# A change to a kernel

A Trainium2 kernel in Tile for eight cores. Each change is traced through the code before it is run; then its result is given, and at the end why.

## The inputs

From the reference program:

~~~python
kernel_name = 'mk_flamingo_gated_d1_seqx_r2_c312c7'
~~~

The reference program's inputs, by name, type and shape, before any split over the cores:

~~~text
x: bfloat16 [16, 224, 512]
ctx_1024: bfloat16 [16, 750, 512]
g_xattn: bfloat16 [1]
g_ffn: bfloat16 [1]
L0_xattn_Wq: bfloat16 [512, 512]
L0_xattn_Wk: bfloat16 [512, 512]
L0_xattn_Wv: bfloat16 [512, 512]
L0_xattn_Wo: bfloat16 [512, 512]
L0_ffn_w1: bfloat16 [8, 512, 2048]
L0_ffn_b1: bfloat16 [8, 2048]
L0_ffn_w2: bfloat16 [8, 2048, 512]
L0_ffn_b2: bfloat16 [8, 512]
~~~

## The kernel

This version passes the check below.

~~~python
import contextlib
import concourse.bass as bass
import concourse.tile as tile
from concourse import mybir
from concourse.masks import make_identity
from concourse.replica_groups import get_cc_xor_peer_info
BF = mybir.dt.bfloat16
F32 = mybir.dt.float32
AF = mybir.ActivationFunctionType
OP = mybir.AluOpType
ET = mybir.EngineType
D, H, DH, FF = 512, 16, 32, 2048
NB, T, S = 2, 224, 750
NT = 2
M = (128, 96)
KC, NKC = 125, 6
CYC = 0.5128
def input_shard_spec():
    e = ("core_a", "core_b", "hbm")
    return {
        "x": (e, None, None),
        "ctx_1024": (e, None, None),
        "L0_ffn_w1": (e, None, None),
        "L0_ffn_b1": (e, None),
        "L0_ffn_w2": (e, None, None),
        "L0_ffn_b2": (e, None),
    }
F0DMA = True
LOADS = "c0 wk0 x00 wk1 x01 c1 wq wv c3 cl x10 x11 wo b1 ga g b"
BEFORE = {}
ORDER = """
warm ident k000 ld_a00 st_a00 k010 ke000 k030 rs_a00 ke010 ld_a01 st_a01 k020 ke030 xn_a00 k011 rs_a01 ke020 tp_a00
xn_a01 ke011 k021 te_a00 tp_a01 ke021 k001 te_a01 k031 ke001 q00 ke031 q02 qe00 s000:348 qe02 q01 sig0001 v01 qe01
sig0000 s001 ve01 v03 sig0010 sig0011 q03 ve03 s002 qe03 ld_a10 v00 sig0020 cl st_a10 ld_a11 sig0021 s010 st_a11
rs_a10 v13 sig0101 ve00 rs_a11 sig0100 s011 xn_a10 v15 sig0110 xn_a11 te_a10 ve13 te_a11 ld0 sig0111 s012 b1e ve15
k131 sig0120 k110 ke131 sig0121 s020 ke110 tg k111 sig0201 b2t ld1 q10 sig0200 ke111 s021 qe10 v05 sig0211 sig0210
s022 ve05 k101 sig0220 ld2 q11 sig0221 ke101 s030 qe11 v02 sig0300 sig0301 s031 ve02 v04 sig0310 ld3 sig0311 k100 ve04
s032 ke100 pv00 sig0321 pv01 sig0320 pve00 s100 pve01 pv02 sig1000 pv03 sig1001 pve02 s101 pve03 k120 sig1010 q12
sig1011 ke120 s102 qe12 o00 sig1020 sig1021 s110 oe00 o01 sig1101 st_f00 sig1100 v14 oe01 rs_f00 s111 ve14 v10 sig1111
st_f01 sig1110 k121 ve10 rs_f01 s112 xn_f00 v11 sig1120 xn_f01 x1b00 te_f00 ke121 te_f01 sig1121 s120 ve11 v12 enter
sig1200 x1b01 sig1201 k130 ve12 s121 ke130 q13 sig1211 f02 qe13 sig1210 s122 fe02 f05 sig1221 sig1220 f04 fe05 s130
fe04 f00 sig1300 sig1301 f07 fe00 s131 fe07 f01 sig1310 sig1311 f03 fe01 s132 fe03 pv12 sig1320 pv10 sig1321 pve12
pv11 pve10 ge1 pv13 pve11 ge2 f06 pve13 ge0 o10 fe06 o11 oe10 ge3 st_f10 yB0 yB1 oe11 rs_f10 yB2 yB3 st_f11 yA0 yeB
rs_f11 yA1 xn_f10 sendB xn_f11 x1b10 tp_f10 yA2 te_f10 x1b11 tp_f11 yA3 te_f11 f16 yeA sendA f11 fe16 f13 fe11 f12
fe13 f14 fe12 f17 fe14 f10 fe17 f15 fe10 yE0 fe15 yE1 yE2 yE3 yG0 yeE yG1 sendE yG2 yG3 yF0 yeG yF1 sendG yF2 yF3 yC0
yeF yC1 yC2 sendF yC3 yD0 yeC yD1 yD2 yD3 yeD sendC sendD
"""
class Plan:
    def __init__(self):
        self.emit = {}
    def add(self, name, eng, dur, emit, **scheduling):
        self.emit[name] = emit
def kernel(tc: tile.TileContext, ins: dict, outs: list) -> None:
    nc = tc.nc
    out = outs[0]
    x_in, ctx_in = ins["x"], ins["ctx_1024"]
    wq, wk, wv, wo = (ins["L0_xattn_W" + c] for c in "qkvo")
    w1_in, b1_in, w2_in, b2_in = (ins["L0_ffn_" + c] for c in ("w1", "b1", "w2", "b2"))
    ctx_rows = ctx_in.rearrange("b s d -> (b s) d")
    st = contextlib.ExitStack()
    with st:
        sb = st.enter_context(tc.sbuf_pool(name="sb", bufs=1))
        rot = st.enter_context(tc.sbuf_pool(name="rot", bufs=2))
        pp = st.enter_context(tc.sbuf_pool(name="pp", bufs=4))
        gen = st.enter_context(tc.psum_pool(name="gen", bufs=2))
        scp = st.enter_context(tc.psum_pool(name="scp", bufs=3))
        ident = sb.tile([128, 128], BF, name="ident")
        warm = sb.tile([128, 192], BF, name="warm")
        wkT = sb.tile([128, 4, 512], BF, name="wkT")
        wqT = sb.tile([128, 4, 512], BF, name="wqT")
        wvT = sb.tile([128, 4, 512], BF, name="wvT")
        woT = sb.tile([128, 4, 512], BF, name="woT")
        ctxT = sb.tile([128, 4, 1504], BF, name="ctxT")
        ctxL = sb.tile([128, 4, 16], BF, name="ctxL")
        xs = [sb.tile([128, NT, D], BF, name=f"xs{b}") for b in range(NB)]
        w1 = sb.tile([128, 4, FF], BF, name="w1")
        w2 = sb.tile([128, 16, D], BF, name="w2")
        b1r = sb.tile([128, 16], BF, name="b1r")
        b1c = sb.tile([128, 16], F32, name="b1c")
        b2b = sb.tile([128, D], BF, name="b2b")
        b2t = sb.tile([128, D], F32, name="b2t")
        gb = sb.tile([128, 2], BF, name="gb")
        tg = sb.tile([128, 2], F32, name="tg")
        mhalf = sb.tile([128, 2], F32, name="mhalf")
        scr = sb.tile([128, 2], F32, name="scr")
        kT = sb.tile([128, 4, 1500], BF, name="kT")
        V = sb.tile([128, 12, D], BF, name="V")
        qT = [sb.tile([128, 4, T], BF, name=f"qT{b}") for b in range(NB)]
        xnT = [sb.tile([128, 4, T], BF, name=f"xnT{b}") for b in range(NB)]
        x2T = xnT
        oT = [sb.tile([128, 4, T], BF, name=f"oT{b}") for b in range(NB)]
        x1 = [[sb.tile([128, D], F32, name=f"x1_{b}{t}") for t in range(NT)] for b in range(NB)]
        pre = sb.tile([128, 16, T], F32, name="pre", tag="preh")
        hT = [sb.tile([128, 16, T], BF, name="hT0"), None]
        groups = {"f": 1, "h": 2, "q": 4}
        pieces = [("A", 0, "f", 0, 512), ("B", 0, "h", 0, 256), ("C", 0, "q", 0, 128),
                  ("D", 1, "q", 0, 128), ("E", 1, "f", 0, 256), ("F", 1, "f", 256, 512), ("G", 1, "h", 0, 256)]
        first_tok = {"f": 0, "h": 128, "q": 192}
        wide = [sb.tile([128, 8, D], BF, name="wide0"), None]
        half = [sb.tile([128, 8, 256], BF, name=f"half{i}") for i in range(2)]
        narrow = [sb.tile([96, 8, D], BF, name=f"narrow{b}") for b in range(NB)]
        def landing(piece):
            key, b, grp, lo, hi = piece
            if grp != "f":
                return narrow[b][0:64, :, :] if grp == "h" else narrow[b][64:96, :, :]
            return wide[0][:] if b == 0 else half[lo // 256][:]
        mm = nc.tensor.matmul
        P = Plan()
        live = {}
        tr = nc.sync.dma_start_transpose
        def xload(b, t):
            nc.sync.dma_start(out=xs[b][:M[t], t, :], in_=x_in[b, 128 * t:128 * t + M[t], :])
        def ctx(lo, hi):
            return lambda: tr(out=ctxT[:, :, lo:hi], in_=ctx_rows[lo:hi, :])
        def weight(to, src, lo=0, hi=D):
            return lambda: tr(out=to[:, :, lo:hi], in_=src[lo:hi, :])
        loads = dict(
            c0=(448, ctx(0, 448)), c1=(304, ctx(448, 752)), c3=(736, ctx(752, 1488)),
            wk0=(256, weight(wkT, wk, 0, 256)), wk1=(256, weight(wkT, wk, 256, 512)),
            wq=(512, weight(wqT, wq)), wv=(512, weight(wvT, wv)), wo=(512, weight(woT, wo)),
            cl=(16, lambda: tr(out=ctxL[:], in_=ctx_rows[1484:1500, :])),
            x00=(-128, lambda: xload(0, 0)), x01=(-96, lambda: xload(0, 1)), x10=(-128, lambda: xload(1, 0)), x11=(-96, lambda: xload(1, 1)),
            ga=(-20, lambda: nc.sync.dma_start(out=gb[:, 0:1], in_=ins["g_xattn"][:].unsqueeze(0).to_broadcast([128, 1]))),
            g=(-20, lambda: nc.sync.dma_start(out=gb[:, 1:2], in_=ins["g_ffn"][:].unsqueeze(0).to_broadcast([128, 1]))),
            b1=(16, lambda: tr(out=b1r[:], in_=b1_in[:, :].rearrange("a (c p) -> (a c) p", p=128))),
            b=(-128, lambda: nc.sync.dma_start(out=b2b[:], in_=b2_in[:, :].to_broadcast([128, D]))))
        arrive, end, was = {}, 1000, None
        for name in LOADS.split():
            rows, start = loads[name]
            start()
            end += {(1, 1): 280, (0, 1): 190, (1, 0): 105, (0, 0): 190}.get((was, rows > 0), 245)
            end += 3.5 * rows if rows > 0 else -2.85 * rows
            was = int(rows > 0)
            end += 700 if name == "cl" else 0
            arrive[name] = end + 950
        w1v = w1_in[0].rearrange("(c p) f -> p c f", p=128)
        w2v = w2_in[0].rearrange("(c p) d -> p c d", p=128)
        nc.vector.memset(warm[:], 0.0)
        nc.vector.memset(mhalf[:], -0.5)
        nc.scalar.activation(scr[:], mhalf[:], AF.Sigmoid)
        make_identity(nc, ident[:])
        def filler(w):
            cols = live.pop("fill", 0)
            while cols > 32:
                n = min(cols, 192)
                mm(w[:, 0:n], lhsT=warm[:, 0:128], rhs=warm[:, 0:n], start=True, stop=True)
                cols -= n
        def psum(key, shape, dt=F32):
            t = gen.tile(shape, dt, name="g_" + key, tag="gen")
            live[key] = t
            if dt is F32 and len(shape) == 2 and shape[1] == 512:
                filler(t)
            live.pop("fill", 0)
            return t
        def warmup():
            w = psum("warm", [128, 512])
            for _ in range(24):
                mm(w[:, 0:192], lhsT=warm[:, 0:128], rhs=warm[:], start=True, stop=True)
        P.add("warm", "PE", 4200, warmup, prio=0, take={"gen": 1}, give={"gen": 1}, at=600)
        small = {}
        def ln(tag, src, b, t, deps, prio):
            m = M[t]
            def stats():
                s6 = rot.tile([m, 6], F32, name="s6_" + tag, tag="s6")
                mv = sb.tile([m, 2], F32, name="mv_" + tag)
                ve = sb.tile([m, 1], F32, name="ve_" + tag)
                small[tag] = dict(mv=mv, ve=ve)
                nc.vector.bn_stats(out=s6[:], in_=src())
                nc.vector.bn_aggr(out=mv[:], in_=s6[:])
                nc.vector.tensor_scalar(out=ve[:], in0=mv[:, 1:2], scalar1=1e-5, scalar2=None, op0=OP.add)
            P.add("st_" + tag, "DVE", 1000, stats, deps=deps, prio=prio)
            def rstd():
                r = sb.tile([m, 1], F32, name="rs_" + tag)
                small[tag]["rs"] = r
                nc.gpsimd.tensor_tensor(out=r[:], in0=small[tag]["ve"][:], in1=mhalf[:m, 0:1], op=OP.pow)
            P.add("rs_" + tag, "POOL", 505, rstd, deps=["st_" + tag], prio=prio)
            def norm():
                xn = rot.tile([m, D], BF, name="xn_" + tag, tag="xn")
                small[tag]["xn"] = xn
                nc.vector.tensor_scalar(out=xn[:], in0=src(), scalar1=small[tag]["mv"][:, 0:1],
                                        scalar2=small[tag]["rs"][:], op0=OP.subtract, op1=OP.mult)
            P.add("xn_" + tag, "DVE", 456, norm, deps=["rs_" + tag], prio=prio)
        def transposes(tag, dst, t, prio, by_dma):
            m, cols = M[t], slice(128 * t, 128 * t + M[t])
            if by_dma:
                P.add("te_" + tag, "SP", 100, lambda: nc.sync.dma_start_transpose(out=dst[:, :, cols], in_=small[tag]["xn"][:]),
                      deps=["xn_" + tag], prio=prio, lat=2900)
                return
            def pe():
                p = psum("T" + tag, [128, 4, m], BF)
                for k in range(4):
                    nc.tensor.transpose(p[:, k, :], small[tag]["xn"][:, k * 128:(k + 1) * 128], ident[:m, :m])
            P.add("tp_" + tag, "PE", 260, pe, deps=["xn_" + tag, "ident"], prio=prio, take={"gen": 1}, lat=200)
            def ev():
                nc.vector.tensor_copy(out=dst[:, :, cols], in_=live["T" + tag][:])
            P.add("te_" + tag, "DVE", 310, ev, deps=["tp_" + tag], prio=prio, give={"gen": 1})
        P.add("ident", "POOL", 10, lambda: None, prio=0, at=700)
        for n, (wt, wv_, lo) in enumerate(((w1, w1v, 0), (w1, w1v, 1), (w2, w2v, 0), (w2, w2v, 1))):
            def wload(n=n, wt=wt, wv_=wv_, lo=lo):
                cut = (slice(None), slice(None), slice(lo * 1024, lo * 1024 + 1024)) if n < 2 else (slice(None), slice(lo * 8, lo * 8 + 8))
                nc.sync.dma_start(out=wt[cut], in_=wv_[cut])
            P.add(f"ld{n}", "SP", 3180, wload, deps=[], after=["te_a11"] if n == 0 else [f"ld{n - 1}"], lat=2000)
        def gate():
            nc.scalar.activation(tg[:], gb[:], AF.Tanh)
        P.add("tg", "ACT", 300, gate, prio=3, at=arrive["g"])
        P.add("b1e", "DVE", 120, lambda: nc.vector.tensor_copy(out=b1c[:], in_=b1r[:]), prio=1, at=arrive["b1"])
        P.add("b2t", "POOL", 1534, lambda: nc.gpsimd.tensor_scalar(out=b2t[:], in0=b2b[:], scalar1=tg[:, 1:2], scalar2=None, op0=OP.mult),
              deps=["tg"], prio=3, at=arrive["b"])
        P.add("cl", "DVE", 120, lambda: nc.vector.tensor_copy(out=ctxT[:, :, 1488:1500], in_=ctxL[:, :, 4:16]), prio=2, at=arrive["cl"])
        for b in range(NB):
            for t in range(NT):
                tag = f"a{b}{t}"
                src = (lambda b=b, t=t: xs[b][:M[t], t, :])
                dep_at = arrive[f"x{b}{t}"]
                P.add(f"ld_{tag}", "POOL", 1, lambda: None, prio=0, at=dep_at, lat=0)
                ln(tag, src, b, t, [f"ld_{tag}"], 1 if b == 0 else 3)
                transposes(tag, xnT[b], t, 1 if b == 0 else 3.2, b == 1)
            for g in range(4):
                def qpe(b=b, g=g):
                    p = psum(f"q{b}{g}", [128, 512])
                    for k in range(4):
                        mm(p[:, 0:T], lhsT=wqT[:, k, g * 128:(g + 1) * 128], rhs=xnT[b][:, k, :], start=k == 0, stop=k == 3)
                def qev(b=b, g=g):
                    nc.vector.tensor_copy(out=qT[b][:, g, :], in_=live[f"q{b}{g}"][:, 0:T])
                P.add(f"q{b}{g}", "PE", 4 * T * CYC, qpe, deps=[f"te_a{b}{t}" for t in range(NT)],
                      prio=(1.5 if b == 0 else 4.0) + g * 0.2, at=arrive["wq"], take={"gen": 1}, lat=200)
                P.add(f"qe{b}{g}", "DVE", 298, qev, deps=[f"q{b}{g}"], prio=1.5, give={"gen": 1})
                for hf in range(2):
                    lo, hi = ((0, 448), (448, 750)) if b == 0 else ((750, 1125), (1125, 1500))
                    lo, hi = (lo, hi)[hf] if isinstance(lo, tuple) else (lo, hi)
                    early = b == 0
                    def kpe(b=b, g=g, hf=hf, lo=lo, hi=hi, early=early):
                        if early:
                            p = scp.tile([128, 2, 512], F32, name=f"k{b}{g}{hf}", tag="sc")[:, 0, :]
                            filler(p)
                            p = p[:, 0:hi - lo]
                            live[f"k{b}{g}{hf}"] = p
                        else:
                            p = psum(f"k{b}{g}{hf}", [128, hi - lo])
                        for k in range(4):
                            mm(p, lhsT=wkT[:, k, g * 128:(g + 1) * 128], rhs=ctxT[:, k, lo:hi], start=k == 0, stop=k == 3)
                    def kev(b=b, g=g, hf=hf, lo=lo, hi=hi, early=early):
                        src = live[f"k{b}{g}{hf}"]
                        if early:
                            nc.scalar.copy(out=kT[:, g, lo:hi], in_=src)
                        else:
                            nc.vector.tensor_copy(out=kT[:, g, lo:hi], in_=src[:])
                    at = max(arrive["wk0" if g < 2 else "wk1"], arrive[("c0", "c1")[hf] if b == 0 else ("c3", "cl")[hf]])
                    slots = {"sc": 2} if early else {"gen": 1}
                    P.add(f"k{b}{g}{hf}", "PE", 4 * (hi - lo) * (CYC if b or hf else 0.43), kpe, deps=["cl"] if b and hf else [],
                          prio=(1.6 if b == 0 else 4.0) + g * 0.2, at=at, take=slots, lat=200)
                    P.add(f"ke{b}{g}{hf}", "ACT" if early else "DVE", 370 if early else 455, kev, deps=[f"k{b}{g}{hf}"], prio=1.6 if b == 0 else 3, give=slots)
            for c in range(NKC):
                lo = b * S + c * KC
                def vpe(b=b, c=c, lo=lo):
                    p = psum(f"v{b}{c}", [128, D])
                    for k in range(4):
                        mm(p[:KC, :], lhsT=ctxT[:, k, lo:lo + KC], rhs=wvT[:, k, :], start=k == 0, stop=k == 3)
                def vev(b=b, c=c):
                    nc.vector.tensor_copy(out=V[:KC, b * NKC + c, :], in_=live[f"v{b}{c}"][:KC, :])
                P.add(f"v{b}{c}", "PE", 4 * D * CYC, vpe, deps=["cl"] if b else [], prio=2.9 if b == 0 else 4.9,
                      at=max(arrive["wv"], arrive["c1" if b == 0 else "c3"]), take={"gen": 1}, lat=200)
                P.add(f"ve{b}{c}", "DVE", 598, vev, deps=[f"v{b}{c}"], prio=3, give={"gen": 1})
        for b in range(NB):
            for g in range(4):
                for dc in range(3):
                    first = dc == 0
                    def spe(b=b, g=g, dc=dc, first=first):
                        if first:
                            live[f"pt{b}{g}"] = pp.tile([128, 4, NKC, T], BF, name=f"pt{b}{g}", tag="pt")
                        tl = [scp.tile([128, 2, 512], F32, name=f"s{b}{g}{dc}{i}", tag="sc") for i in range(2)]
                        live[f"s{b}{g}{dc}"] = tl
                        for j in range(2):
                            lo = b * S + (dc * 2 + j) * KC
                            for q in range(4):
                                mm(tl[q // 2][:KC, q % 2, j * T:(j + 1) * T],
                                   lhsT=kT[32 * q:32 * q + 32, g, lo:lo + KC], rhs=qT[b][32 * q:32 * q + 32, g, :],
                                   start=True, stop=True, tile_position=(32 * q, 0))
                    deps = [f"qe{b}{g}", f"ke{b}{g}0"] + ([f"ke{b}{g}1"] if dc else [])
                    if b == 0 and dc == 0:
                        deps = [f"qe{b}{g}", f"ke{b}{g}0"]
                    P.add(f"s{b}{g}{dc}", "PE", 230, spe, deps=deps, prio=0.0, lat=200,
                          take={"sc": 4, **({"pt": 1} if first else {})}, mode="row",
                          after=[live["prev_s"]] if "prev_s" in live else [])
                    live["prev_s"] = f"s{b}{g}{dc}"
                    for i in range(2):
                        def sig(b=b, g=g, dc=dc, i=i):
                            nc.scalar.activation(live[f"pt{b}{g}"][:KC, 2 * i:2 * i + 2, 2 * dc:2 * dc + 2, :].rearrange("p h c q -> p h (c q)"),
                                                 live[f"s{b}{g}{dc}"][i][:KC, :, 0:2 * T], AF.Sigmoid, scale=DH ** -0.5)
                        P.add(f"sig{b}{g}{dc}{i}", "ACT", 798, sig, deps=[f"s{b}{g}{dc}"], prio=5 + b, give={"sc": 2})
                def pv(b=b, g=g):
                    p = psum(f"pv{b}{g}", [128, T])
                    for c in range(NKC):
                        for q in range(4):
                            hd = (4 * g + q) * DH
                            mm(p[32 * q:32 * q + 32, :], lhsT=V[:KC, b * NKC + c, hd:hd + DH],
                               rhs=live[f"pt{b}{g}"][:KC, q, c, :], start=c == 0, stop=c == NKC - 1, tile_position=(0, 32 * q))
                def pve(b=b, g=g):
                    nc.vector.tensor_copy(out=oT[b][:, g, :], in_=live[f"pv{b}{g}"][:])
                nxt = 4 * b + g + 1
                P.add(f"pv{b}{g}", "PE", 690, pv, deps=[f"sig{b}{g}{dc}{i}" for dc in range(3) for i in range(2)] + [f"ve{b}{c}" for c in range(NKC)],
                      prio=-1, after=[f"s{nxt // 4}{nxt % 4}1"] if nxt < 8 else [], take={"gen": 1}, give={"pt": 1}, mode="col", lat=200)
                P.add(f"pve{b}{g}", "DVE", 298, pve, deps=[f"pv{b}{g}"], prio=1, give={"gen": 1})
            for t in range(NT):
                m = M[t]
                def ope(b=b, t=t, m=m):
                    p = psum(f"o{b}{t}", [128, D])
                    for g in range(4):
                        mm(p[:m, :], lhsT=oT[b][:, g, 128 * t:128 * t + m], rhs=woT[:, g, :], start=g == 0, stop=g == 3)
                def oev(b=b, t=t, m=m):
                    nc.vector.scalar_tensor_tensor(out=x1[b][t][:m, :], in0=live[f"o{b}{t}"][:m, :], scalar=tg[:m, 0:1],
                                                   in1=xs[b][:m, t, :], op0=OP.mult, op1=OP.add)
                P.add(f"o{b}{t}", "PE", 4 * D * CYC, ope, deps=[f"pve{b}{g}" for g in range(4)] + ["tg"], prio=1.0,
                      at=arrive["wo"], take={"gen": 1}, lat=200)
                P.add(f"oe{b}{t}", "DVE", 663, oev, deps=[f"o{b}{t}"], prio=0.5, give={"gen": 1})
                tag = f"f{b}{t}"
                ln(tag, (lambda b=b, t=t, m=m: x1[b][t][:m, :]), b, t, [f"oe{b}{t}"], 0.6)
                transposes(tag, x2T[b], t, 0.8, F0DMA and b == 0)
                P.add(f"x1b{b}{t}", "POOL", 1217, lambda b=b, t=t, m=m: nc.gpsimd.tensor_tensor(
                    out=x1[b][t][:m, :], in0=x1[b][t][:m, :], in1=b2t[:m, :], op=OP.add), deps=[f"xn_{tag}", "b2t"], prio=5)
            for fp in range(8):
                def f1(b=b, fp=fp):
                    p = psum(f"f{b}{fp}", [128, 2, T])
                    for j in range(2):
                        f = 2 * fp + j
                        for k in range(4):
                            mm(p[:, j, :], lhsT=w1[:, k, f * 128:(f + 1) * 128], rhs=x2T[b][:, k, :], start=k == 0, stop=k == 3)
                P.add(f"f{b}{fp}", "PE", 8 * T * CYC, f1, deps=[f"te_f{b}{t}" for t in range(NT)] + ["ld0" if fp < 4 else "ld1"], prio=5.0 + b + 0.01 * fp, take={"gen": 1}, lat=200)
                if b == 0:
                    def fe(b=b, fp=fp):
                        for j in range(2):
                            f = 2 * fp + j
                            nc.vector.tensor_scalar(out=pre[:, f, :], in0=live[f"f{b}{fp}"][:, j, :], scalar1=b1c[:, f:f + 1], scalar2=None, op0=OP.add)
                    P.add(f"fe{b}{fp}", "DVE", 716, fe, deps=[f"f{b}{fp}", "b1e"], prio=4, give={"gen": 1})
                else:
                    def fe(b=b, fp=fp):
                        if hT[b] is None:
                            hT[b] = sb.tile([128, 16, T], BF, name="hT1", tag="preh")
                        for j in range(2):
                            f = 2 * fp + j
                            nc.scalar.activation(hT[b][:, f, :], live[f"f{b}{fp}"][:, j, :], AF.Gelu_apprx_tanh, bias=b1c[:, f:f + 1])
                    P.add(f"fe{b}{fp}", "ACT", 662, fe, deps=[f"f{b}{fp}", "b1e"], after=["ge3"], prio=7, give={"gen": 1})
            if b == 0:
                for i in range(4):
                    def ge(i=i):
                        nc.scalar.activation(hT[0][:, 4 * i:4 * i + 4, :], pre[:, 4 * i:4 * i + 4, :], AF.Gelu_apprx_tanh)
                    P.add(f"ge{i}", "ACT", 840 + (1300 if i == 0 else 0), ge, deps=[f"fe0{fp}" for fp in (2 * i, 2 * i + 1)], after=["sig1321"], prio=0)
        for c, piece in enumerate(pieces):
            key, b, grp, lo, hi = piece
            w, split = hi - lo, groups[grp]
            n, tok = 128 // split, first_tok[grp]
            for kq in range(4):
                def f2(kq=kq, key=key, b=b, lo=lo, hi=hi, w=w, split=split, n=n, tok=tok):
                    if kq == 0:
                        psum("y" + key, [128, w])
                    p = live["y" + key]
                    for f in range(4 * kq, 4 * kq + 4):
                        for q in range(split):
                            at = dict(tile_position=(0, n * q)) if split > 1 else {}
                            mm(p[n * q:n * q + n, :], lhsT=hT[b][:, f, tok:tok + n], rhs=w2[:, f, D // split * q + lo:D // split * q + hi],
                               start=f == 0, stop=f == 15, **at)
                deps = ["ld2" if kq < 2 else "ld3"]
                deps += [f"ge{i}" for i in range(kq + 1)] if b == 0 else [f"fe1{fp}" for fp in range(2 * kq + 2)]
                after = [f"y{key}{kq - 1}"] if kq else [f"y{BEFORE[key]}3"] if key in BEFORE else []
                P.add(f"y{key}{kq}", "PE", 4 * w * CYC, f2, deps=deps, after=after, prio=7.0 + c - 0.01 * kq,
                      take={"gen": 1} if kq == 0 else None, lat=200 if kq == 3 else 0, mode=None if split == 1 else split)
            def yev(key=key, b=b, lo=lo, hi=hi, split=split, n=n, tok=tok, to=landing(piece)):
                y, t, row = live["y" + key], tok // 128, tok % 128
                w = hi - lo
                for q in range(split):
                    cols = slice(w * q, w * q + w) if split > 1 else slice(0, w)
                    res = x1[b][t][row:row + n, w * q:w * q + w] if split > 1 else x1[b][t][:, lo:hi]
                    nc.vector.scalar_tensor_tensor(out=to[:, 0, cols], in0=y[n * q:n * q + n, :], scalar=tg[n * q:n * q + n, 1:2],
                                                   in1=res, op0=OP.mult, op1=OP.add)
            P.add(f"ye{key}", "DVE", (130 + 1.04 * w) * split, yev, deps=[f"y{key}3", f"x1b{b}{0 if grp == 'f' else 1}"], prio=0.3, give={"gen": 1})
        allout = out.rearrange("(r b) t d -> b t r d", b=NB)
        sem_of = {p[0]: n for n, p in enumerate(pieces)}
        def collect():
            if "cc" not in live:
                live["cc"] = st.enter_context(tc.collective(replica_groups=[list(range(8))],
                                                            shared_outs=[e[:] for e in [wide[0]] + half + narrow], sems=len(pieces)))
            return live["cc"]
        def store(key, b, grp, lo, hi):
            n, tok = 128 // groups[grp], first_tok[grp]
            lo, hi = (lo, hi) if grp == "f" else (0, D)
            nc.sync.dma_start(out=allout[b, tok:tok + n, :, lo:hi], in_=landing((key, b, grp, lo, hi)))
        P.add("enter", "POOL", 200, collect, at=40000, after=["te_a11", "te_f00", "te_f01"] if F0DMA else ["te_a11"], prio=0)
        for n, piece in enumerate(pieces):
            key = piece[0]
            def send(n=n, key=key, piece=piece):
                cc = collect()
                sem = cc.sems[sem_of[key]]
                ev = landing(piece)
                for arm in tc.SwitchCoreId([ET.Pool, ET.SP], n=512):
                    r = arm.logical % 8
                    if r:
                        to = get_cc_xor_peer_info(arm.logical, r, node_id_4=arm.node_id_4)
                        cc.remote_dma(ev[:, r, :], ev[:, 0, :], remote_sem=sem, pid=to.peer_pid,
                                      routing_id=to.peer_routing_id, dma_engine_mask=to.peer_dma_mask)
                    else:
                        inc = 0
                        if n == 0:
                            cc.wait_entry_barrier(synchronizes=[ev])
                        for q in range(1, 8):
                            back = get_cc_xor_peer_info(arm.logical + q, q, node_id_4=arm.node_id_4)
                            inc += bin(back.peer_dma_mask).count("1")
                        cc.wait_inc(sem, inc, acquire=[ev])
                        store(*piece)
            kb = 128 // groups[piece[2]] * (D if piece[2] != "f" else piece[4] - piece[3]) // 512
            P.add(f"send{key}", "POOL", 300, send, deps=[f"ye{key}", "enter"], prio=1, lat=1600 + 19 * kb)
            P.add(f"store{key}", "DMA", 22.75 * kb, lambda: None, deps=[f"send{key}"])
        with tc.manual_schedule(engines={ET.PE, ET.Activation, ET.DVE, ET.Pool, ET.SP}):
            for item in ORDER.split():
                name, _, cols = item.partition(":")
                if cols:
                    live["fill"] = int(cols)
                P.emit[name]()
~~~

## The check

Each version is built for the chip and then run in the instruction-level simulator with its race detector on. The run must end, and the outputs must be finite and agree with the reference within bounds. A version can fail by a data race, a semaphore race, a deadlock, NaN or inf, wrong values, a read of memory that it has not written, or a refusal by the build. The simulator fills memory that was never written with NaN and refuses most reads of bytes that still belong to an earlier tile. Tile gives a tile its slot at its first write; tiles of one tag take their slots in the order in which the code first writes them, while other ready work may be reordered; a deadlock over slots is found when the kernel is built.

## Change 1, to the kernel above

~~~diff
--- before.py
+++ after.py
@@ -368,9 +368,12 @@
                 y, t, row = live["y" + key], tok // 128, tok % 128
                 w = hi - lo
                 for q in range(split):
+                    vec = nc.vector
+                    if key == "D" and q == split - 1:
+                        vec = nc.gpsimd
                     cols = slice(w * q, w * q + w) if split > 1 else slice(0, w)
                     res = x1[b][t][row:row + n, w * q:w * q + w] if split > 1 else x1[b][t][:, lo:hi]
-                    nc.vector.scalar_tensor_tensor(out=to[:, 0, cols], in0=y[n * q:n * q + n, :], scalar=tg[n * q:n * q + n, 1:2],
+                    vec.scalar_tensor_tensor(out=to[:, 0, cols], in0=y[n * q:n * q + n, :], scalar=tg[n * q:n * q + n, 1:2],
                                                    in1=res, op0=OP.mult, op1=OP.add)
             P.add(f"ye{key}", "DVE", (130 + 1.04 * w) * split, yev, deps=[f"y{key}3", f"x1b{b}{0 if grp == 'f' else 1}"], prio=0.3, give={"gen": 1})
         allout = out.rearrange("(r b) t d -> b t r d", b=NB)
~~~

### Trace

1. The diff has one hunk, inside `yev`. It adds `vec = nc.vector`, replaced by `vec = nc.gpsimd` when `key == "D" and q == split - 1`, and the `scalar_tensor_tensor` call goes through `vec`. Touched: output `to[:, 0, cols]` in `narrow[1][64:96]`, input `y` (a PSUM tile of tag "gen"), scalar `tg`, and `res` from `x1[1][1]`. No tag, shape, semaphore count or index changes.

2. Which calls move? `pieces` holds `("D", 1, "q", 0, 128)`, and `groups["q"]` is 4, so `split = 4`, `n = 32`, `w = 128`, `tok = 192`, `t = 1`, `row = 64`.
 - q=0: VectorE, `y[0:32]`, `res = x1[1][1][64:96, 0:128]`, output columns 0:128.
 - q=1 and q=2: VectorE, `y[32:64]` and `y[64:96]`, output columns 128:256 and 256:384.
 - q=3: GpSimd, `y[96:128, :]`, `tg[96:128, 1:2]`, `x1[1][1][64:96, 384:512]`, output `narrow[1][64:96, 0, 384:512]`.
 For the other keys, A, B, C, E, F and G, `vec` stays `nc.vector`. Exactly one instruction changes engine, and `ORDER` contains `yeD`, so it is emitted.

3. Where does `in0` live? `f2` at kq=0 runs `psum("y" + key, [128, w])`, which calls `gen.tile(shape, dt, name="g_" + key, tag="gen")`. The pool is `gen = st.enter_context(tc.psum_pool(name="gen", bufs=2))`. Then `live["yD"]` is that tile, with no copy into SBUF between `mm(p[n * q:n * q + n, :], ...)` and `yev`. So `y[96:128, :]` is a PSUM operand handed to a GpSimd instruction.

4. Is that operand legal? The Trainium skill's page on PSUM states that GpSimd can neither read nor write PSUM, that it has no port to it, and that any GpSimd operation with a PSUM operand fails the back end's verifier. Could the engine be reassigned? `nc.gpsimd` names the engine explicitly; only engine-agnostic operations are routed, and this is not one. The operand is therefore illegal on every schedule.

5. Do the existing GpSimd instructions show the same situation? `rs_` reads `ve` and `mhalf`, both from `sb`; `x1b` reads `x1` and `b2t`, both SBUF; `b2t` reads `b2b` and `tg`, both SBUF. None of them takes a tile from `gen` or `scp`. The moved call is the only one with PSUM on that engine, so the passing version gives no counterexample.

6. Other operands: `tg` is written by `nc.scalar.activation(tg[:], gb[:], AF.Tanh)` over 128 partitions, long before. `x1[1][1][64:96]` is written by `oe11` and updated by `x1b11`, both placed before `yeD` in `ORDER`. The output `narrow[1][64:96, 0, 384:512]` is disjoint from the three VectorE column ranges. No unwritten read appears here.

7. Ordering: would the send see all four parts? `sendD` passes `ev[:, 0, :]` to `cc.remote_dma`, and the read covers columns 0:512. It comes after `yeD` in `ORDER`, and Tile tracks the write by tile access whichever engine makes it. The send is issued on Pool. Pool issue order alone would not give completion, but the tracked dependency does give a wait. This suspicion closes without a race.

8. A bank conflict: could VectorE reading `y[64:96]` and GpSimd reading `y[96:128]` collide? They touch different 32-partition quadrants, and same-bank pairs of different engines within a tensor are serialized anyway. The question is also moot, since GpSimd has no path into PSUM at all. The slot of "gen" would be released after the last reader; `yD` is the last tile of that tag in `ORDER`, so no later writer waits on it and no slot cycle arises.

9. Weighing: the one certain fault is the PSUM operand `y[96:128, :]` on `nc.gpsimd`, met while the instruction is built or verified, before any simulation. Races, slot deadlock and value errors were tested and closed, and would come later in any case. The forecast is that the build refuses the kernel for an operand its engine cannot reach.

Verdict before the run: the build refuses it (chance of passing: 2 in 100).

### Result

The version was refused by the build.

~~~text
ValueError: I-4459: Engine Pool is invalid for TensorScalarPtr instruction. Must be DVE. A scalar_tensor_tensor runs only on the Vector engine (DVE), and the compiler refuses the program. Use nc.vector.scalar_tensor_tensor
~~~

## Trying a fix

The message says that Pool may not run a TensorScalarPtr instruction, the form that `scalar_tensor_tensor` takes here; only DVE runs it. For piece D, `split` is 4, so at q=3 the added `vec = nc.gpsimd` sends that call to Pool. Steps 3 and 4 found a second fault in the same call, which the message does not name: `y[96:128, :]` lies in PSUM, out of GpSimd's reach. A repair that keeps work on Pool must supply an instruction that Pool has, with SBUF operands only. VectorE can scale that quarter out of PSUM, and Pool can do the residual add as `tensor_tensor`. A new `sb` tile would need 512 bytes per partition where roughly 256 seem left, so the scratch takes the finished tag "xn". No other printed call has this slip.

~~~diff
--- before.py
+++ after.py
@@ -369,10 +369,13 @@
                 w = hi - lo
                 for q in range(split):
-                    vec = nc.vector
-                    if key == "D" and q == split - 1:
-                        vec = nc.gpsimd
                     cols = slice(w * q, w * q + w) if split > 1 else slice(0, w)
                     res = x1[b][t][row:row + n, w * q:w * q + w] if split > 1 else x1[b][t][:, lo:hi]
-                    vec.scalar_tensor_tensor(out=to[:, 0, cols], in0=y[n * q:n * q + n, :], scalar=tg[n * q:n * q + n, 1:2],
+                    if key == "D" and q == split - 1:
+                        z = rot.tile([96, 128], F32, name="zD", tag="xn")
+                        nc.vector.tensor_scalar(out=z[row:row + n, :], in0=y[n * q:n * q + n, :], scalar1=tg[n * q:n * q + n, 1:2],
+                                                scalar2=None, op0=OP.mult)
+                        nc.gpsimd.tensor_tensor(out=to[:, 0, cols], in0=z[row:row + n, :], in1=res, op=OP.add)
+                        continue
+                    nc.vector.scalar_tensor_tensor(out=to[:, 0, cols], in0=y[n * q:n * q + n, :], scalar=tg[n * q:n * q + n, 1:2],
                                                    in1=res, op0=OP.mult, op1=OP.add)
             P.add(f"ye{key}", "DVE", (130 + 1.04 * w) * split, yev, deps=[f"y{key}3", f"x1b{b}{0 if grp == 'f' else 1}"], prio=0.3, give={"gen": 1})
~~~

Pool now runs a `tensor_tensor` on SBUF operands that all start at partition 64. The scratch takes 512 of the 1024 bytes of an "xn" slot, free after `tp_f10`. `x1b11` wrote `res` on Pool from partition 0, hence on other Q7 cores; VectorE waits for it in `yeG`, and Pool waits for VectorE's later scratch write, so the read is ordered. The send's wait on Pool's write is the main remaining risk. Chance of passing: 85 in 100.

The patched version passed the check.

The run confirms that the patched version builds and passes the check; it was not run on a chip. The patch cures the fault. It gives up part of the move: VectorE still does the multiply, and Pool only the add. The refusal is of `scalar_tensor_tensor`, not of every pointer scalar on Pool: `b2t` runs `tensor_scalar` with the pointer scalar `tg[:, 1:2]` there. The space estimate that led to tag "xn" was not tested.

## Why change 1 failed

The builder accepts `scalar_tensor_tensor` on VectorE alone. That rule comes from the message, which mentions no memory, so moving the operands to SBUF would likely not have been enough (not run). The bar on PSUM operands for GpSimd is a separate rule, from the Trainium skill's PSUM page. Before the change the line used `nc.vector` for every q, which satisfied both.

On a chip. The build refuses this version, so no program exists and nothing reaches a chip.

The trace in hindsight. The forecast of a refusal was right, but by another cause than the reported one. Step 4 decided it on the PSUM operand; that illegality is real by the skill page, but the message refuses the operation on its engine. Step 9 is false where it says "the one certain fault": there are two. Step 5 compared only the memories of the existing GpSimd calls; their operations are `tensor_tensor` and `tensor_scalar`, none of them `scalar_tensor_tensor`. The numbers of step 2 recount correctly. The refused version never reached the simulator, so its result tests nothing in steps 7 and 8. The patched version has neither illegality, and its pass shows that a send after a Pool write of this piece is ordered in the simulator.

To carry over. When a call is moved to another engine, check first that the engine accepts that very operation, and separately that it can reach each operand's memory; one legal `tensor_tensor` or `tensor_scalar` on GpSimd does not cover `scalar_tensor_tensor`.
